# A change to a kernel

A Trainium2 kernel in raw Bass. Each change is traced through the code before it is run; then its result is given, and at the end why.

## The inputs

The reference program's inputs, by name, type and shape:

~~~text
x: float32 [16, 128, 128]
cond_1024: float32 [16, 128]
L0_cond_Wx: float32 [128, 512]
L0_cond_Wh: float32 [128, 512]
L0_cond_b: float32 [512]
L0_attn_Wq: float32 [128, 16, 64]
L0_attn_Wkv_down: float32 [128, 32]
L0_attn_Wk_up: float32 [32, 16, 64]
L0_attn_Wv_up: float32 [32, 16, 64]
L0_attn_Wout: float32 [16, 64, 128]
L0_cond2_Wz: float32 [256, 128]
L0_cond2_bz: float32 [128]
L0_cond2_Wr: float32 [256, 128]
L0_cond2_br: float32 [128]
L0_cond2_Wh: float32 [256, 128]
L0_cond2_bh: float32 [128]
L0_cond2_Wp: float32 [128, 128]
L0_cond2_bp: float32 [128]
L0_ffn_gate_w: float32 [8, 128]
L0_ffn_w1: float32 [8, 128, 512]
L0_ffn_b1: float32 [8, 512]
L0_ffn_w2: float32 [8, 512, 128]
L0_ffn_b2: float32 [8, 128]
~~~

## The kernel

This version passes the check below. Parts that the changes do not touch are left out, as marked.

~~~python
import numpy as np
import concourse.bass as bass
from concourse import mybir
from contextlib import ExitStack
B, T, D = 16, 128, 128
H, HD, LD = 16, 64, 32
E, F = 8, 512
GS = 8
TOK = GS * B
NG = T // GS
TB = 8
NBLK = T // TB
HQ = 4
HG = H // HQ
NU = B // 4
FC = F // 128
NEG = -1.0e30
SH = 256.0
SW = 256.0
SP = SH * SW
W1_STEP = (17, 18, 19, 20, 21, 22, 23, 25)
LAG = 18
LAST = T + LAG
O_S, O_T, O_V, O_P = 2, 4, 5, 9
WARM_END = 30
FOLDS = (3, 4, 5, 6)
NHID = 8
STEPS = LAST + 8
TILES = [[0]] + [[2 * m - 1, 2 * m] for m in range(1, 7)] + [[13], [14], [15]]
NVIS = len(TILES)
UPS_ONE = (0, 0, 1, 1, 2, 2, 3, 3)
UPS_TWO = (30, 31, 32, 33, 38, 39, 40, 41)
FIRST_UP = {0: 30, 7: LAST - 8, 8: LAST - 4, 9: LAST}
DOWNS_TWO = ((34, "A", 0, 0), (34, "B", 0, 1), (35, "A", 1, 0), (35, "B", 1, 1), (36, "A", 2, 0), (36, "B", 2, 1),
             (37, "B", 3, 0), (38, "B", 3, 1), (42, "A", 4, 0), (42, "B", 4, 1), (43, "A", 5, 0), (43, "B", 5, 1),
             (44, "A", 6, 0), (44, "B", 6, 1), (45, "B", 7, 0), (46, "B", 7, 1))
DOWNS_FIRST = ((34, "A"), (34, "B"), (35, "A"), (35, "B"), (36, "A"), (36, "B"), (37, "B"), (38, "B"))
def unit_at(k, o):
    q, u = divmod(k - o, TB)
    return NU * (q - 1) + u if u < NU and 1 <= q <= NBLK else None
def period_at(k):
    q, r = divmod(k - O_P, TB)
    return q - 1 if r == 0 and 1 <= q <= NBLK else None
def latents_at(k):
    return k // GS - 1 if k % GS == 0 and GS <= k <= T else None
def visit_of(i):
    return [(m, tiles.index(i)) for m, tiles in enumerate(TILES) if i in tiles][0]
def route_stages(i):
    at = GS * i + (26 if i < NG - 1 else 25)
    return (at, at + 1, at + 2, at + 3, at + 3) if i > 12 else (at, at + 1, at + 6, at + 8, at + 8)
def down_bank(k, slot):
    return "Y" if slot == "B" else "C" if k % TB in (2, 3) and k < LAST else "V"
def up_tasks():
    tasks = {}
    for m, tiles in enumerate(TILES):
        for e in range(E):
            if len(tiles) == 1:
                tasks.setdefault((FIRST_UP[m] + UPS_ONE[e], e % 2), []).append((m, e, (0, 1, 2, 3)))
            else:
                for half in range(2):
                    tasks.setdefault((2 * TB * m + UPS_TWO[e], half), []).append((m, e, (2 * half, 2 * half + 1)))
    return tasks
def down_groups():
    groups = {}
    for m, tiles in enumerate(TILES):
# ... lines 66 to 70 left out
        else:
            for e in range(E):
                at, slot = DOWNS_FIRST[e] if m == 0 else (FIRST_UP[m] + 4 + e // 2, "AB"[e % 2])
                groups.setdefault((at, slot), []).append((m, e, 0))
    return groups
ROUTES, FIRST, SOFT, PICK, GATES = ({route_stages(i)[n]: i for i in range(NG)} for n in range(5))
UPS = up_tasks()
UP_NO, GELUS = {}, {}
# ... lines 79 to 82 left out
DOWN_AT = down_groups()
ORDER = {}
# ... lines 85 to 87 left out
def gelus_before(k, half=None):
    done = [GELUS[(m, e, h)] for (at, h), ups in UPS.items() if at < k and half in (None, h) for m, e, c in ups]
    return max(done, default=0)
def gelus_of(m, e):
    return max(n for (vm, ve, h), n in GELUS.items() if (vm, ve) == (m, e))
def downs_before(k, bank):
    return max([ORDER[d] + 1 for (at, slot), ds in DOWN_AT.items() if down_bank(at, slot) == bank and at < k for d in ds], default=0)
def count(at, upto):
    return len([k for k in range(upto) if at(k) is not None])
TO_GELU = [k for k, half in UPS if half == 0 and (k - 1, 0) not in UPS]
TO_EXP = [TB + O_S] + [k + 2 for k, half in UPS if half == 0 and (k + 1, 0) not in UPS and k < T]
def startup_fill(k):
    return 0 if k in FOLDS else 2
def slots_used(m, tg):
    return len([n for n in range(m) if n % 3 == m % 3 and tg < len(TILES[n])])
def build(nc, a, out):
    f32 = mybir.dt.float32
    f16 = mybir.dt.float16
    bf16 = mybir.dt.bfloat16
    ALU = mybir.AluOpType
    ACT = mybir.ActivationFunctionType
    AX = mybir.AxisListType
    ctx = ExitStack()
    with ctx:
        def sb(name, shape, dt=f32):
            return ctx.enter_context(nc.sbuf_tensor(name, shape, dt))
        def pb(name, shape, dt=f32):
            return ctx.enter_context(nc.psum_tensor(name, shape, dt))
        def sem(name):
            return ctx.enter_context(nc.semaphore(name))
        ident = sb("ident", [128, 128])
        ident16 = sb("ident16", [128, 128], bf16)
        ind32 = sb("ind32", [128, 512])
        ind = sb("ind", [128, 512], bf16)
        gscale = sb("gscale", [128, 2])
        mask32 = sb("mask32", [128, TB])
        cmask = sb("cmask", [128, 4, TB], bf16)
        bias = sb("bias", [128, 2, 128])
        biasP = sb("biasP", [128, 2, 128], bf16)
        b1 = sb("b1", [128, E, FC])
        b2 = sb("b2", [128, E * D])
        b2P = sb("b2P", [128, E * D], bf16)
        onesP = sb("onesP", [128, 128], bf16)
        still = sb("still", [128, 512], bf16)
        lWx = sb("lWx", [128, 4, 128])
        lWh = sb("lWh", [128, 4, 128])
        lWhi = sb("lWhi", [128, 4, 128], f16)
        lWlo = sb("lWlo", [128, 4, 128], f16)
        Wkvd = sb("Wkvd", [128, HQ, LD])
        Wqkhi = sb("Wqkhi", [128, H * LD], f16)
        Wqklo = sb("Wqklo", [128, H * LD], f16)
        Wkvdhi = sb("Wkvdhi", [128, HQ * LD], f16)
        Wkvdlo = sb("Wkvdlo", [128, HQ * LD], f16)
        Wvo = sb("Wvo", [128, HG, D])
        gWx = sb("gWx", [128, 3, 128])
        gWh = sb("gWh", [128, 3, 128])
        gW1 = sb("gW1", [128, 3, 128])
        gW2 = sb("gW2", [128, 3, 128])
        gWhi = sb("gWhi", [128, 2, 128], f16)
        gWlo = sb("gWlo", [128, 2, 128], f16)
        gWp = sb("gWp", [128, 128])
        gateW = sb("gateW", [128, E])
        tri = sb("tri", [128, E, E])
        w1 = sb("w1", [128, E, F])
        w1hi = sb("w1hi", [128, E, F], f16)
        w1lo = sb("w1lo", [128, E, F], f16)
        w2 = sb("w2", [128, E, FC, D])
        xT = sb("xT", [128, T * B])
        x1T = sb("x1T", [128, T * B])
        h0T = sb("h0T", [128, B])
        hhi = sb("hhi", [128, T + 1, B], f16)
        hlo = sb("hlo", [128, T + 1, B], f16)
        g8 = sb("g8", [128, T + 2, B])
        gp = g8[:, T, :]
        ghi = sb("ghi", [128, T, B], f16)
        glo = sb("glo", [128, T, B], f16)
        lT = sb("lT", [128, 5, B])
        lP = sb("lP", [128, 2, B])
        lC = sb("lC", [128, B])
# ... lines 167 to 173 left out
        latT = sb("latT", [128, B, T])
        lathi = sb("lathi", [128, B, T], f16)
        latlo = sb("latlo", [128, B, T], f16)
        latNhi = sb("latNhi", [128, B, LD + 1], f16)
        latNlo = sb("latNlo", [128, B, LD + 1], f16)
        qh = sb("qh", [128, 2, B, 2, HG, TB], f16)
        qbd = sb("qbd", [128, 2, 4, 2, HQ, 32], f16)
        mx = sb("mx", [128, 2, 4])
        P = sb("P", [128, 2, 4, 128])
        PThi = sb("PThi", [128, 2, 4, 128], f16)
        PTlo = sb("PTlo", [128, 2, 4, 128], f16)
        rs = sb("rs", [128, 4])
        On = sb("On", [128, 4, LD])
        OT = sb("OT", [128, 2, NU, 4, 32])
        hid = sb("hid", [128, NHID, FC, 2 * TOK])
        early = hid[0:HD, :, :, :].rearrange("p s c t -> p (s c t)")
        WqT = early[:, 0:2048].rearrange("p (h d) -> p h d", h=H)
# ... lines 191 to 206 left out
        pL = pb("pL", [128, 4, GS, B])
# ... lines 208 to 219 left out
        loaded_x0 = sem("loaded_x0")
        loaded_x = sem("loaded_x")
        loaded_fold = sem("loaded_fold")
        loaded_att = sem("loaded_att")
# ... lines 224 to 231 left out
        set_lo = sem("set_lo")
        set_lwx = sem("set_lwx")
        fold_qk = sem("fold_qk")
        fold_vo = sem("fold_vo")
        set_qk = sem("set_qk")
        set_qklo = sem("set_qklo")
        set_kvd = sem("set_kvd")
        set_vo = sem("set_vo")
        set_mask = sem("set_mask")
        set_gru = sem("set_gru")
        set_b2 = sem("set_b2")
        set_ones = sem("set_ones")
        set_b2lo = sem("set_b2lo")
        set_w1hi = sem("set_w1hi")
        set_w1 = sem("set_w1")
        l_gates = sem("l_gates")
        l_tanh = sem("l_tanh")
        l_mul = sem("l_mul")
        l_c = sem("l_c")
        l_tc = sem("l_tc")
        l_hi = sem("l_hi")
        l_h = sem("l_h")
        l_lo = sem("l_lo")
        g_rz = sem("g_rz")
        g_tanh = sem("g_tanh")
        g_rh = sem("g_rh")
        g_a = sem("g_a")
        g_cand = sem("g_cand")
        g_c = sem("g_c")
        g_b = sem("g_b")
        g_hi = sem("g_hi")
        g_h = sem("g_h")
        g_lo = sem("g_lo")
        g_prop = sem("g_prop")
        g_p = sem("g_p")
        lat_mm = sem("lat_mm")
        lat_done = sem("lat_done")
        lat_split = sem("lat_split")
        latn_done = sem("latn_done")
        q_mm = sem("q_mm")
        q_hi = sem("q_hi")
        q_lo = sem("q_lo")
        qbd_done = [sem(f"qbd_done{n}") for n in range(2)]
        s_mm = sem("s_mm")
        mx_done = sem("mx_done")
        exp_done = sem("exp_done")
        pt_mm = sem("pt_mm")
        pt_done = sem("pt_done")
        pt_split = sem("pt_split")
        o_mm = sem("o_mm")
        rs_done = sem("rs_done")
        on_done = sem("on_done")
        ot_done = sem("ot_done")
        proj_mm = sem("proj_mm")
        x1_done = sem("x1_done")
        r_mm = sem("r_mm")
        r_copy = sem("r_copy")
        r_th = sem("r_th")
        r_cmp = sem("r_cmp")
        r_rank = sem("r_rank")
        r_ranked = sem("r_ranked")
        route = [sem(f"route{n}") for n in range(2)]
        up_mm = sem("up_mm")
        gelu = sem("gelu")
        down_mm = sem("down_mm")
        acc_done = sem("acc_done")
        stored = [sem(f"stored{n}") for n in range(6)]
        block = ctx.enter_context(nc.Block())
        def whole(t):
            return t[tuple(slice(None) for _ in t.shape)]
        GATE = (slice(0, 3), slice(3, 4))
        HALVES = (0.5, 1.0)
        NCLEAR = 12
        PARTS = (0, 64, 96)
        def S_of(L, n):
            return (pS if n % 2 else pH[0])[:, :].rearrange("p (j t) -> p j t", j=4)[:, :, 0:L]
        V_ = pV[:, 0:256].rearrange("p (j c) -> p j c", j=4)
        def seq(t, p):
            return t[:, :].rearrange("p (t b) -> p t b", b=B)[:, TB * p:TB * (p + 1), :].rearrange("p t b -> p b t")
        def bank_of(k, slot):
            return {"Y": pY, "C": pC, "V": pV}[down_bank(k, slot)]
        def keys(p):
            return TB * (p + 1)
        @block.sync
        def _(sp):
            sp.dma_start(whole(lWh), a["lWh"]).then_inc(loaded_w, 16)
            sp.dma_start(whole(lWx), a["lWx"]).then_inc(loaded_lx, 16)
            sp.wait_ge(cleared, 2)
            for q in PARTS:
# ... lines 321 to 334 left out
            def spread_queries(n):
                p, u = divmod(n, NU)
                if u == 0:
                    sp.wait_ge(q_lo, p + 1)
                if n == 0:
                    sp.wait_ge(cleared, NCLEAR)
                if n >= 2:
                    sp.wait_ge(s_mm, n - 1)
                for q in range(HQ):
                    r = slice(32 * q, 32 * q + 32)
                    sp.dma_start(qbd[r, n % 2, :, :, q, :].rearrange("p j l c -> p (j l) c"),
                                 qh[r, p % 2, 4 * u:4 * u + 4, :, :, :].rearrange("p b l g t -> p (b l) (g t)")).then_inc(qbd_done[n % 2], 16)
            def store(i):
                m, tg = visit_of(i)
                sp.wait_ge(acc_done, ORDER[(m, E - 1, tg)] + 1)
                row = (2 + i) * TOK
                sp.dma_start(out[row:row + TOK, :], acc[:, m % 3, tg, :]).then_inc(stored[2 * (m % 3) + tg], 16)
            for k in range(STEPS + 2):
                n = unit_at(k, O_S)
                if unit_at(k + 1, O_S) is not None and (n is None or n + 1 != unit_at(k + 1, O_S)):
                    spread_queries(unit_at(k + 1, O_S))
                if unit_at(k + 2, O_S) is not None and unit_at(k + 1, O_S) is not None:
                    spread_queries(unit_at(k + 2, O_S))
                for i in range(NG):
                    m, tg = visit_of(i)
                    if (m, E - 1, tg) in DOWN_AT.get((k - 2, "A"), []) + DOWN_AT.get((k - 2, "B"), []):
# ... lines 361 to 367 left out
        def _(pool):
# ... lines 369 to 371 left out
            pool.memset(whole(lT), 0.0).then_inc(cleared, 1)
            pool.memset(whole(b2), 0.0).then_inc(cleared, 1)
            pool.memset(whole(P), 0.0).then_inc(cleared, 1)
            pool.memset(whole(qbd), 0.0).then_inc(cleared, 1)
            pool.wait_ge(loaded_i, 3 * 16)
            pool.tensor_copy(whole(ind), whole(ind32)).then_inc(set_ind, 1)
            pool.wait_ge(set_bias, 6)
            pool.memset(whole(lathi), 0.0).then_inc(cleared, 1)
            pool.memset(whole(latlo), 0.0).then_inc(cleared, 1)
            pool.memset(latNhi[:, :, LD:LD + 1], 1.0).then_inc(cleared, 1)
            pool.memset(latNlo[:, :, LD:LD + 1], 0.0).then_inc(cleared, 1)
            pool.memset(g8[:, T + 1, :], SH / 2).then_inc(cleared, 1)
            assert NCLEAR == 12
            pool.memset(whole(onesP), 0.0).then_inc(set_ones, 1)
            pool.wait_ge(set_ones, 1)
            for q in PARTS:
                pool.memset(onesP[q:q + 1, :], 1.0).then_inc(set_ones, 1)
            pool.wait_ge(set_ones, 4)
            def split_latents(G):
                c = slice(GS * G, GS * G + GS)
                pool.wait_ge(lat_done, G + 1)
                pool.tensor_copy(lathi[:, :, c], latT[:, :, c]).then_inc(lat_split, 1)
                pool.wait_ge(lat_split, 2 * G + 1)
                pool.tensor_tensor(latlo[:, :, c], latT[:, :, c], lathi[:, :, c], ALU.subtract).then_inc(lat_split, 1)
                pool.wait_ge(lat_split, 2 * G + 2)
            def rank_experts(n):
                e, g = eq[:, n % 2, :, :], gt[:, n % 2, :, :]
                pool.wait_ge(r_cmp, 2 * n + 1)
                pool.tensor_tensor(e, e, tri[:, :, :], ALU.mult).then_inc(r_rank, 1)
                pool.wait_ge(r_cmp, 2 * n + 2)
                pool.wait_ge(r_rank, 2 * n + 1)
                pool.tensor_tensor(g, g, e, ALU.add).then_inc(r_rank, 1)
                pool.wait_ge(r_rank, 2 * n + 2)
            for k in range(STEPS):
                if latents_at(k) is not None:
                    split_latents(latents_at(k))
                if k in FIRST:
                    rank_experts(FIRST[k])
        @block.tensor
        def _(pe):
            def mm(o, lhsT, rhs, start=False, stop=True):
                return nc.tensor.matmul(o, lhsT=lhsT, rhs=rhs, start=start, stop=stop, skip_group_check=True)
            def flat(t):
                return t.rearrange("p a b -> p (a b)")
            def keep_warm(k, n):
                if k == 8:
                    pe.wait_ge(set_vo, 1)
                for _ in range(n):
                    mm((pY if k < 8 else pH[1])[:, :], still[:, 0:128], still[:, :], start=True)
            def l_fill(G):
                if G:
                    pe.wait_ge(l_tanh, GS * G)
                mm(pL[:, :, :, :].rearrange("p g s b -> p (g s b)"), biasP[:, 0, :], ind[:, :], start=True)
                if G == 0:
                    pe.wait_ge(set_lwx, 2)
                    pe.wait_ge(loaded_x0, 16)
                if G == 1:
                    pe.wait_ge(loaded_x, 16)
                for g in range(4):
                    mm(pL[:, g, :, :].rearrange("p s b -> p (s b)"), lWx[:, g, :], xT[:, G * TOK:(G + 1) * TOK])
            def l_step(t):
                s = t % GS
                if t:
                    pe.wait_ge(l_hi, t)
                for g in range(4):
                    mm(pL[:, g, s, :], lWhi[:, g, :], hhi[:, t, :])
                    mm(pL[:, g, s, :], lWlo[:, g, :], hhi[:, t, :])
                if t:
                    pe.wait_ge(l_lo, t)
                for g in range(4):
                    last = mm(pL[:, g, s, :], lWhi[:, g, :], hlo[:, t, :])
                last.then_inc(l_gates, 1)
            def lat_q(G, k):
                hi, lo = (flat(t[:, GS * G + 1:GS * G + GS + 1, :]) for t in (hhi, hlo))
                pe.wait_ge(l_lo, GS * G + GS)
                if G == 0:
                    pe.wait_ge(set_kvd, 2)
                    pe.wait_ge(set_qk, 1)
                    pe.wait_ge(set_qklo, 1)
                before = [ORDER[d] for (j, slot), ds in DOWN_AT.items() if slot == "B" and j < k for d in ds]
                if downs_before(k, "Y"):
                    pe.wait_ge(acc_done, downs_before(k, "Y"))
                if G:
                    pe.wait_ge(lat_done, G)
                M = pY[:, 3 * TOK:4 * TOK]
                mm(M, Wkvdhi[:, :], hi, start=True)
                mm(M, Wkvdhi[:, :], lo)
                mm(M, Wkvdlo[:, :], hi).then_inc(lat_mm, 1)
                if count(lambda j: unit_at(j, O_T), k):
                    pe.wait_ge(pt_split, count(lambda j: unit_at(j, O_T), k))
                for g in range(HG):
                    Y, heads = pC[:, TOK * g:TOK * (g + 1)], slice(128 * g, 128 * (g + 1))
                    mm(Y, Wqkhi[:, heads], hi, start=True)
                    mm(Y, Wqkhi[:, heads], lo)
                    last = mm(Y, Wqklo[:, heads], hi)
                last.then_inc(q_mm, 1)
            def scores(n, k):
                p, u = divmod(n, NU)
# ... lines 470 to 482 left out
                for j in range(4):
                    b = 4 * u + j
                    S = S4[:, j, :]
                    mm(S, flat(qbd[:, n % 2, j, 0, :, :]), lathi[:, b, 0:L])
                    mm(S, flat(qbd[:, n % 2, j, 0, :, :]), latlo[:, b, 0:L])
                    last = mm(S, flat(qbd[:, n % 2, j, 1, :, :]), lathi[:, b, 0:L])
                last.then_inc(s_mm, 1)
            def turn_probs(n, k):
                pe.wait_ge(exp_done, 4 * (n + 1))
                pe.wait_ge(q_lo, n // NU + 1)
                if n:
                    pe.wait_ge(pt_split, n)
                if downs_before(k, "C"):
                    pe.wait_ge(acc_done, downs_before(k, "C"))
                for j in range(4):
                    last = nc.tensor.transpose(pC[:, 128 * j:128 * (j + 1)], P[:, n % 2, j, :], ident[:, :])
                last.then_inc(pt_mm, 1)
            def copied(k):
                routed = len([j for j in ROUTES if j < k])
                if routed:
                    pe.wait_ge(r_copy, 2 * routed)
            def values(n, k):
# ... lines 505 to 512 left out
                for j in range(4):
# ... lines 514 to 516 left out
                    last = mm(V_[:, j, 0:LD + 1], PTlo[:, n % 2, j, :], latNhi[:, b, :])
                last.then_inc(o_mm, 1)
            def project(p):
                pe.wait_ge(ot_done, NU * (p + 1))
                if p == 0:
                    pe.wait_ge(set_vo, 1)
                else:
                    pe.wait_ge(x1_done, p)
                pe.wait_ge(exp_done, 4 * NU * (p + 1))
                for g in range(HG):
                    o = OT[:, p % 2, :, :, TB * g:TB * (g + 1)].rearrange("p u j t -> p (u j) t")
                    last = mm(pS[:, 0:TOK], Wvo[:, g, :], o, start=(g == 0))
                last.then_inc(proj_mm, 1)
            def g_fill(G):
                if G == 0:
                    pe.wait_ge(set_gru, 8)
                    pe.wait_ge(set_gbias, 6)
                else:
                    pe.wait_ge(g_c, GS * G)
                pe.wait_ge(x1_done, G + 1)
                mm(pG[:, :, :, :].rearrange("p g s b -> p (g s b)"), biasP[:, 1, :], ind[:, :], start=True)
                for g in range(3):
                    mm(pG[:, g, :, :].rearrange("p s b -> p (s b)"), gWx[:, g, :], x1T[:, G * TOK:(G + 1) * TOK])
            def g_step(t):
# ... lines 541 to 545 left out
                else:
# ... lines 547 to 551 left out
                    for g in range(2):
                        last = mm(pG[:, g, s, :], gWhi[:, g, :], glo[:, t - 1, :])
                last.then_inc(g_rz, 1)
            def g_candidate(t):
                pe.wait_ge(g_rh, t + 1)
                W = gW1 if t % 4 == 0 else gW2
                mm(pG[:, 2, t % GS, :], W[:, 2, :], gRZ[:, 0, :]).then_inc(g_cand, 1)
            def g_propagate(t):
                pe.wait_ge(g_h, t + 1)
                mm(pG[:, 3, (t + 1) % GS, :], gWp[:, :], g8[:, t, :]).then_inc(g_prop, 1)
            def route_x(n, k):
                pe.wait_ge(g_h, GS * (n + 1))
                copied(k)
                pe.wait_ge(on_done, count(lambda j: unit_at(j, O_V), k + 1))
                if downs_before(k + 1, "V"):
                    pe.wait_ge(acc_done, downs_before(k + 1, "V"))
                mm(pV[:, 256:256 + E], flat(g8[:, GS * n:GS * (n + 1), :]), gateW[:, :], start=True)
                nc.tensor.transpose(pV[:, 384:512], x1T[:, n * TOK:(n + 1) * TOK], ident[:, :]).then_inc(r_mm, 1)
            def expert_up(m, e, half, chunks, k):
                if UP_NO[(m, e, half)] == 0:
                    pe.wait_ge(set_w1, E)
                tiles = TILES[m]
                W = len(tiles) * TOK
                pe.wait_ge(g_lo, GS * (tiles[-1] + 1))
                if gelus_before(k, half):
                    pe.wait_ge(gelu, gelus_before(k, half))
# ... lines 578 to 580 left out
                for at, c in enumerate(chunks):
# ... lines 582 to 584 left out
                    last = mm(Y, w1lo[:, e, cols], hi)
                last.then_inc(up_mm, 1)
            def experts_down(k, slot):
                for at, (m, e, tg) in enumerate(DOWN_AT[(k, slot)]):
# ... lines 589 to 604 left out
                    Y = bank_of(k, slot)[:, D * at:D * (at + 1)]
                    mm(Y, onesP[:, :], b2P[:, D * e:D * (e + 1)], start=(at == 0))
                    for c in range(FC):
                        last = mm(Y, hid[:, e % NHID, c, TOK * tg:TOK * (tg + 1)], w2[:, e, c, :])
                    last.then_inc(down_mm, 1)
            pe.wait_ge(set_still, 1)
            keep_warm(0, 20)
# ... lines 612 to 616 left out
            for k in range(STEPS):
# ... lines 618 to 659 left out
                if k in (3, 4):
                    pe.wait_ge(loaded_fold, 4 * 16)
                    for h in range(8 * (k - 3), 8 * (k - 2)):
                        last = mm(pH[0][:, LD * h:LD * (h + 1)], WqT[:, h, :], WkT[:, h, :], start=(h % 8 == 0))
                    last.then_inc(fold_qk, 1)
                if k in (5, 6):
                    for h in range(8 * (k - 5), 8 * (k - 4)):
                        q, hg = h % HQ, h // HQ
                        last = mm(pH[1][32 * q:32 * q + 32, D * hg:D * (hg + 1)], WvT[:, h, :], Wout[:, h, :], start=True)
                    last.then_inc(fold_vo, 1)
                if k < WARM_END:
                    keep_warm(k, startup_fill(k))
# ... lines 672 to 676 left out
        def _(act):
            A = nc.scalar.activation
            act.dma_start(whole(h0T), a["h0T"]).then_inc(loaded_h, 16)
            act.dma_start(xT[:, 0:TOK], a["xT"][:, 0:TOK]).then_inc(loaded_x0, 16)
            act.wait_ge(cleared, 3)
            for q in PARTS:
                act.dma_start(ind32[q:q + 4, :], a["ind"][0:4, :]).then_inc(loaded_i, 16)
            act.wait_ge(loaded_w, 16)
            for g, half in zip(GATE, HALVES):
                A(lWhi[:, g, :], lWh[:, g, :], ACT.Copy, scale=half * SW).then_inc(set_hi, 1)
            act.wait_ge(loaded_h, 16)
            A(hhi[:, 0, :], h0T[:, :], ACT.Copy, scale=SH).then_inc(set_hi, 1)
            act.wait_ge(loaded_lx, 16)
            for g, half in zip(GATE, HALVES):
                A(lWx[:, g, :], lWx[:, g, :], ACT.Copy, scale=half * SP).then_inc(set_lwx, 1)
            act.dma_start(xT[:, TOK:], a["xT"][:, TOK:]).then_inc(loaded_x, 16)
            act.wait_ge(cleared, 4)
            act.wait_ge(set_still, 1)
            def setup(k):
                if k == 4:
                    act.wait_ge(loaded_att, 3 * 16)
                    A(Wkvdhi[:, :], Wkvd[:, :, :].rearrange("p q c -> p (q c)"), ACT.Copy, scale=SW).then_inc(set_kvd, 1)
                    A(ident16[:, :], ident[:, :], ACT.Copy).then_inc(set_mask, 1)
                if k == 6:
                    act.wait_ge(fold_qk, 2)
                    A(Wqkhi[:, :], pH[0][:, :], ACT.Copy, scale=SW / HD ** 0.5).then_inc(set_qk, 1)
                if k == 7:
                    act.wait_ge(fold_vo, 2)
                    A(Wvo[:, :, :].rearrange("p g d -> p (g d)"), pH[1][:, :], ACT.Copy).then_inc(set_vo, 1)
                if k == 9:
                    act.wait_ge(loaded_gru, 4 * 16)
                    A(gW1[:, :, :], gWh[:, :, :], ACT.Copy, scale=0.5 * SP).then_inc(set_gru, 1)
                if k == 10:
                    A(gW2[:, :, :], gWh[:, :, :], ACT.Copy, scale=0.5 * SW).then_inc(set_gru, 1)
                if k == 13:
                    A(gWx[:, 0:2, :], gWx[:, 0:2, :], ACT.Copy, scale=0.5 * SP).then_inc(set_gru, 1)
                    A(gWx[:, 2, :], gWx[:, 2, :], ACT.Copy, scale=SP).then_inc(set_gru, 1)
                if k == 15:
                    A(gWp[:, :], gWp[:, :], ACT.Copy, scale=SW).then_inc(set_gru, 1)
                    A(gateW[:, :], gateW[:, :], ACT.Copy, scale=1.0 / SH).then_inc(set_gru, 1)
                    act.wait_ge(set_gru, 2)
                    A(gWhi[:, :, :], gW2[:, 0:2, :], ACT.Copy).then_inc(set_gru, 1)
                if k in (26, 27):
                    c = slice(512 * (k - 26), 512 * (k - 25))
                    act.wait_ge(loaded_b2, 3 * 16)
                    A(b2P[:, c], b2[:, c], ACT.Copy).then_inc(set_b2, 1)
                if k in (28, 29):
                    c = slice(512 * (k - 28), 512 * (k - 27))
                    act.wait_ge(set_b2lo, k - 27)
                    A(b2P[64:128, c], b2[64:128, c], ACT.Copy).then_inc(set_b2, 1)
                if k in (30, 31):
                    c = slice(512 * (k - 30), 512 * (k - 29))
                    act.wait_ge(set_b2lo, k - 27)
                    A(b2P[96:128, c], b2[96:128, c], ACT.Copy).then_inc(set_b2, 1)
                if k in W1_STEP:
                    e = W1_STEP.index(k)
                    act.wait_ge(loaded_moe, 4 * 16)
                    A(w1hi[:, e, :], w1[:, e, :], ACT.Copy, scale=SW).then_inc(set_w1hi, 1)
                if k == 12:
                    act.wait_ge(loaded_h, 16)
                    A(gp, h0T[:, :], ACT.Copy).then_inc(g_p, 1)
            def q_copy(p):
                act.wait_ge(q_mm, p + 1)
                if p >= 2:
                    for half in range(2):
                        act.wait_ge(qbd_done[half], 16 * HQ * NU // 2 * (p - 1))
                A(qh[:, p % 2, :, 0, :, :], pC[:, :].rearrange("p (g s b) -> p b g s", g=HG, b=B),
                  ACT.Copy, scale=1.0 / SP).then_inc(q_hi, 1)
            def exps(n):
                L = keys(n // NU)
                act.wait_ge(mx_done, n + 1)
                if n == 0:
                    act.wait_ge(cleared, NCLEAR)
                if n >= 2:
                    act.wait_ge(pt_mm, n - 1)
                for j in range(4):
                    A(P[:, n % 2, j, 0:L], S_of(L, n)[:, j, :], ACT.Exp, bias=mx[:, n % 2, j:j + 1]).then_inc(exp_done, 1)
            def pt_copy(n):
                act.wait_ge(pt_mm, n + 1)
                if n >= 2:
                    act.wait_ge(o_mm, n - 1)
                A(PThi[:, n % 2, :, :].rearrange("p j q -> p (j q)"), pC[:, :], ACT.Copy, scale=SH).then_inc(pt_done, 1)
            def activate(m, e, half, chunks):
                n = UP_NO[(m, e, half)]
                act.wait_ge(up_mm, n + 1)
                if n == 0:
                    act.wait_ge(loaded_moe, 4 * 16)
                if m:
                    act.wait_ge(down_mm, max(ORDER[(m - 1, e, tg)] for tg in range(len(TILES[m - 1]))) + 1)
                W = TOK * len(TILES[m])
                for at, c in enumerate(chunks):
                    A(hid[:, e % NHID, c, 0:W], pH[half][:, W * at:W * (at + 1)], ACT.Gelu,
                      bias=b1[:, e, c:c + 1], scale=1.0 / SP).then_inc(gelu, 1)
            for k in range(STEPS):
                t, g = k, k - LAG
                if 0 <= g < T:
                    act.wait_ge(g_rz, g + 1)
                    A(gT[:, :, :], pG[:, 0:2, g % GS, :], ACT.Tanh, scale=1.0 / SP).then_inc(g_tanh, 1)
                if k >= LAG:
                    setup(k)
# ... lines 777 to 786 left out
                if 0 <= g < T:
                    act.wait_ge(g_cand, g + 1)
                    A(gC[:, :], pG[:, 2, g % GS, :], ACT.Tanh, scale=1.0 / SP).then_inc(g_c, 1)
                if t < T:
                    act.wait_ge(l_gates, t + 1)
                    A(lT[:, 0:4, :], pL[:, :, t % GS, :], ACT.Tanh, scale=1.0 / SP).then_inc(l_tanh, 1)
                if unit_at(k, O_T) is not None and not early and k >= LAG:
                    pt_copy(unit_at(k, O_T))
# ... lines 795 to 799 left out
                if 0 <= g < T - 1 and g % 4 == 3:
                    act.wait_ge(g_prop, g // 4 + 1)
                    A(gp, pG[:, 3, (g + 1) % GS, :], ACT.Tanh, scale=1.0 / SP).then_inc(g_p, 1)
                if t < T:
                    act.wait_ge(l_c, t + 1)
                    A(lC[:, :], lT[:, 4, :], ACT.Tanh, scale=0.5).then_inc(l_tc, 1)
                if unit_at(k, O_T) is not None and k < LAG:
                    pt_copy(unit_at(k, O_T))
# ... lines 808 to 820 left out
        def _(dve):
            V = nc.vector
            V.memset(whole(still), 0.0).then_inc(set_still, 1)
            V.memset(latNhi[:, :, 0:LD], 0.0)
            V.memset(latNlo[:, :, 0:LD], 0.0)
            def split_bias(n, at):
                done = set_bias if n == 0 else set_gbias
                col, P32, Pq = gscale[:, n:n + 1], bias[:, n, :], biasP[:, n, :]
                if at == 0:
                    V.tensor_scalar(P32, P32, col, None, ALU.mult).then_inc(done, 1)
                elif at % 2 == 1:
                    q = (0, 64, 96)[at // 2]
                    dve.wait_ge(done, at)
                    V.tensor_copy(Pq[q:128, :], P32[q:128, :]).then_inc(done, 1)
                else:
                    q = (64, 96)[at // 2 - 1]
                    dve.wait_ge(done, at)
                    V.tensor_tensor(P32[q:128, :], P32[q:128, :], Pq[q:128, :], ALU.subtract).then_inc(done, 1)
            dve.wait_ge(set_hi, 3)
            for g, half in zip(GATE, HALVES):
                last = V.scalar_tensor_tensor(lWlo[:, g, :], lWh[:, g, :], half * SW, lWhi[:, g, :], ALU.mult, ALU.subtract)
            last.then_inc(set_lo, 1)
            V.scalar_tensor_tensor(hlo[:, 0, :], h0T[:, :], SH, hhi[:, 0, :], ALU.mult, ALU.subtract).then_inc(set_lo, 1)
            dve.wait_ge(loaded_b, 6 * 16)
            for at in range(6):
                split_bias(0, at)
            def setup(k):
                if k < 6:
                    split_bias(1, k)
                if k == 7:
                    dve.wait_ge(set_kvd, 1)
                    V.scalar_tensor_tensor(Wkvdlo[:, :], Wkvd[:, :, :].rearrange("p q c -> p (q c)"), SW, Wkvdhi[:, :],
                                           ALU.mult, ALU.subtract).then_inc(set_kvd, 1)
                    dve.wait_ge(set_qk, 1)
                    V.scalar_tensor_tensor(Wqklo[:, :], pH[0][:, :], SW / HD ** 0.5, Wqkhi[:, :],
                                           ALU.mult, ALU.subtract).then_inc(set_qklo, 1)
                if k == 16:
                    dve.wait_ge(set_gru, 7)
                    V.tensor_tensor(gWlo[:, :, :], gW2[:, 0:2, :], gWhi[:, :, :], ALU.subtract).then_inc(set_gru, 1)
                if k == 8:
                    V.tensor_copy(cmask[:, :, :], mask32[:, :].unsqueeze(1).to_broadcast([128, 4, TB])).then_inc(set_mask, 1)
            def lat_copy(G):
                dve.wait_ge(lat_mm, G + 1)
                if G == 0:
                    dve.wait_ge(cleared, NCLEAR)
                V.tensor_scalar(latT[:, :, GS * G:GS * G + GS], pY[:, 3 * TOK:4 * TOK].rearrange("p (s b) -> p b s", b=B),
                                1.0 / SP, None, ALU.mult).then_inc(lat_done, 1)
            def q_rest(p):
                dve.wait_ge(q_hi, p + 1)
                V.scalar_tensor_tensor(qh[:, p % 2, :, 1, :, :],
                                       pC[:, :].rearrange("p (g s b) -> p b g s", g=HG, b=B), 1.0 / SP,
                                       qh[:, p % 2, :, 0, :, :], ALU.mult, ALU.subtract).then_inc(q_lo, 1)
            def turn_latents(p, whole_t, turned):
                j = p // 4
                rows = slice(32 * j, 32 * j + 32)
                dve.wait_ge(lat_split, 2 * (p + 1))
                if p:
                    dve.wait_ge(o_mm, NU * p)
                V.transpose(turned[rows, :, 0:LD], whole_t[rows, :, 32 * j:32 * j + 32]).then_inc(latn_done, 1)
            def maximum(n):
                dve.wait_ge(s_mm, n + 1)
                if n >= 2:
                    dve.wait_ge(exp_done, 4 * (n - 1))
                V.tensor_reduce(mx[:, n % 2, :], S_of(keys(n // NU), n), AX.X, ALU.max, negate=True).then_inc(mx_done, 1)
            def pt_rest(n):
                dve.wait_ge(pt_done, n + 1)
                if n >= 2:
                    dve.wait_ge(o_mm, n - 1)
                V.scalar_tensor_tensor(PTlo[:, n % 2, :, :].rearrange("p j q -> p (j q)"), pC[:, :], SH,
                                       PThi[:, n % 2, :, :].rearrange("p j q -> p (j q)"), ALU.mult, ALU.subtract).then_inc(pt_split, 1)
            def invert(n):
                dve.wait_ge(o_mm, n + 1)
                V.reciprocal(rs[:, :].unsqueeze(2), V_[:, :, LD:LD + 1]).then_inc(rs_done, 1)
            def normalise(n):
                dve.wait_ge(rs_done, n + 1)
                V.tensor_tensor(On[:, :, :], V_[:, :, 0:LD], rs[:, :].unsqueeze(2).to_broadcast([128, 4, LD]),
                                ALU.mult).then_inc(on_done, 1)
            def turn_values(n):
                p, u = divmod(n, NU)
                dve.wait_ge(on_done, n + 1)
                if p >= 2:
                    dve.wait_ge(proj_mm, p - 1)
                V.transpose(OT[:, p % 2, u, :, :], On[:, :, :]).then_inc(ot_done, 1)
            def add_x(p):
                dve.wait_ge(proj_mm, p + 1)
                if p == 0:
                    dve.wait_ge(loaded_x, 16)
                    dve.wait_ge(loaded_x0, 16)
                V.tensor_tensor(seq(x1T, p), pS[:, 0:TOK].rearrange("p (b t) -> p b t", b=B), seq(xT, p),
                                ALU.add).then_inc(x1_done, 1)
            def route_copy(n):
                m, tg = visit_of(n)
                h = n % 2
                dve.wait_ge(r_mm, n + 1)
                V.tensor_scalar(lg[:, h, :], pV[:, 256:256 + E], 0.5, None, ALU.mult).then_inc(r_copy, 1)
                if slots_used(m, tg):
                    dve.wait_ge(stored[2 * (m % 3) + tg], 16 * slots_used(m, tg))
                V.tensor_copy(acc[:, m % 3, tg, :], pV[:, 384:512]).then_inc(r_copy, 1)
            def route_first(n):
                h, at = n % 2, 10 * (n // 2)
                dve.wait_ge(r_copy, 2 * n + 1)
                V.tensor_reduce(lmax[:, h, :], lg[:, h, :], AX.X, ALU.max, negate=True).then_inc(route[h], 1)
                li, lj = lg[:, h, :].unsqueeze(2).to_broadcast([128, E, E]), lg[:, h, :].unsqueeze(1).to_broadcast([128, E, E])
                V.tensor_tensor(eq[:, h, :, :], lj, li, ALU.is_equal).then_inc(r_cmp, 1)
                V.tensor_tensor(gt[:, h, :, :], lj, li, ALU.is_gt).then_inc(r_cmp, 1)
            def route_soft(n):
                h, at = n % 2, 10 * (n // 2)
                dve.wait_ge(r_th, n + 1)
                V.tensor_scalar(den[:, h, :], th[:, h, :], -1.0, 1.0, ALU.mult, ALU.add).then_inc(route[h], 1)
                dve.wait_ge(route[h], at + 2)
                V.reciprocal(den[:, h, :], den[:, h, :]).then_inc(route[h], 1)
                dve.wait_ge(route[h], at + 3)
                V.scalar_tensor_tensor(ex[:, h, :], th[:, h, :], 1.0, den[:, h, :], ALU.add, ALU.mult).then_inc(route[h], 1)
            def route_pick(n):
                h, at = n % 2, 10 * (n // 2)
                dve.wait_ge(route[h], at + 4)
                V.tensor_reduce(sums[:, h, 0:1], ex[:, h, :], AX.X, ALU.add).then_inc(route[h], 1)
                dve.wait_ge(r_rank, 2 * n + 2)
                V.tensor_reduce(rank[:, h, :], gt[:, h, :, :], AX.X, ALU.add).then_inc(r_ranked, 1)
                dve.wait_ge(r_ranked, n + 1)
                V.scalar_tensor_tensor(picked[:, h, :], rank[:, h, :], 2.0, ex[:, h, :], ALU.is_lt, ALU.mult).then_inc(route[h], 1)
                dve.wait_ge(route[h], at + 6)
                V.tensor_reduce(sums[:, h, 1:2], picked[:, h, :], AX.X, ALU.add).then_inc(route[h], 1)
            def route_gates(n):
                m, tg = visit_of(n)
                h, at = n % 2, 10 * (n // 2)
                dve.wait_ge(route[h], at + 7)
                V.scalar_tensor_tensor(sums[:, h, 2:3], sums[:, h, 0:1], 1.0e-9, sums[:, h, 1:2], ALU.mult, ALU.add).then_inc(route[h], 1)
                dve.wait_ge(route[h], at + 8)
                V.reciprocal(sums[:, h, 3:4], sums[:, h, 2:3]).then_inc(route[h], 1)
                dve.wait_ge(route[h], at + 9)
                V.tensor_scalar(gates[:, m % 3, tg, :], picked[:, h, :], sums[:, h, 3:4], None, ALU.mult).then_inc(route[h], 1)
            def combine(k, slot):
                dve.wait_ge(down_mm, ORDER[DOWN_AT[(k, slot)][-1]] + 1)
                for at, (m, e, tg) in enumerate(DOWN_AT[(k, slot)]):
                    if e == 0:
                        i = TILES[m][tg]
                        dve.wait_ge(route[i % 2], 10 * (i // 2 + 1))
                        dve.wait_ge(r_copy, 2 * (i + 1))
                    else:
                        dve.wait_ge(acc_done, ORDER[(m, e - 1, tg)] + 1)
                    V.scalar_tensor_tensor(acc[:, m % 3, tg, :], bank_of(k, slot)[:, D * at:D * (at + 1)], gates[:, m % 3, tg, e:e + 1],
                                           acc[:, m % 3, tg, :], ALU.mult, ALU.add).then_inc(acc_done, 1)
            def attention_out(n):
                normalise(n)
                turn_values(n)
# ... lines 967 to 983 left out
            def setup_late(k):
                if k in (27, 28):
                    c = slice(512 * (k - 27), 512 * (k - 26))
                    dve.wait_ge(set_b2, k - 26)
                    V.tensor_tensor(b2[64:128, c], b2[64:128, c], b2P[64:128, c], ALU.subtract).then_inc(set_b2lo, 1)
                if k in (29, 30):
                    c = slice(512 * (k - 29), 512 * (k - 28))
                    dve.wait_ge(set_b2, k - 26)
                    V.tensor_tensor(b2[96:128, c], b2[96:128, c], b2P[96:128, c], ALU.subtract).then_inc(set_b2lo, 1)
                if k - 1 in W1_STEP:
                    e = W1_STEP.index(k - 1)
                    dve.wait_ge(set_w1hi, e + 1)
                    V.scalar_tensor_tensor(w1lo[:, e, :], w1[:, e, :], SW, w1hi[:, e, :], ALU.mult, ALU.subtract).then_inc(set_w1, 1)
            def after_latents(k):
                setup_late(k)
                if latents_at(k) is not None:
                    lat_copy(latents_at(k))
                if latents_at(k - 1) is not None:
                    q_rest(latents_at(k - 1))
                if period_at(k) is not None:
                    add_x(period_at(k))
            for k in range(STEPS):
                t, g = k, k - LAG
                if 0 <= g < T:
# ... lines 1008 to 1010 left out
                    V.scalar_tensor_tensor(gRZ[:, :, :], gT[:, :, :], 1.0, g8[:, at:last + 1:last - at, :],
                                           ALU.add, ALU.mult).then_inc(g_rh, 1)
                    V.scalar_tensor_tensor(gA[:, :], gT[:, 1, :], -1.0, prev, ALU.add, ALU.mult).then_inc(g_a, 1)
                if (k - 1, "B") in DOWN_AT:
                    combine(k - 1, "B")
# ... lines 1016 to 1030 left out
                if 0 <= g < T:
                    dve.wait_ge(g_c, g + 1)
                    V.tensor_tensor(gB[:, :], gRZ[:, 1, :], gC[:, :], ALU.mult).then_inc(g_b, 1)
                    dve.wait_ge(g_b, g + 1)
                    keep = -SH / 2 if g % 4 == 0 else -0.5
                    V.scalar_tensor_tensor(ghi[:, g, :], gA[:, :], keep, gB[:, :], ALU.mult, ALU.add).then_inc(g_hi, 1)
                    V.scalar_tensor_tensor(g8[:, g, :], gA[:, :], keep, gB[:, :], ALU.mult, ALU.add).then_inc(g_h, 1)
                    dve.wait_ge(g_h, g + 1)
                    V.tensor_tensor(glo[:, g, :], g8[:, g, :], ghi[:, g, :], ALU.subtract).then_inc(g_lo, 1)
                if t < T:
                    dve.wait_ge(l_tanh, t + 1)
                    V.scalar_tensor_tensor(lP[:, :, :], lT[:, 0:2, :], 1.0, lT[:, 3:5, :], ALU.add, ALU.mult).then_inc(l_mul, 1)
                    V.tensor_scalar(oK[:, :], lT[:, 2, :], SH / 2, SH / 2, ALU.mult, ALU.add)
                if unit_at(k, O_V) is not None and (k < LAG or k % TB):
                    invert(unit_at(k, O_V))
                if t < T:
                    dve.wait_ge(l_mul, t + 1)
                    V.scalar_tensor_tensor(lT[:, 4, :], lP[:, 1, :], 0.5, lP[:, 0, :], ALU.mult, ALU.add).then_inc(l_c, 1)
                if k >= LAG:
                    between(k)
                if t < T:
                    dve.wait_ge(l_tc, t + 1)
                    V.tensor_tensor(hhi[:, t + 1, :], oK[:, :], lC[:, :], ALU.mult).then_inc(l_hi, 1)
                    V.tensor_tensor(hfull[:, :], oK[:, :], lC[:, :], ALU.mult).then_inc(l_h, 1)
                    dve.wait_ge(l_h, t + 1)
                    V.tensor_tensor(hlo[:, t + 1, :], hfull[:, :], hhi[:, t + 1, :], ALU.subtract).then_inc(l_lo, 1)
                if k < LAG:
                    after_latents(k)
# ... lines 1059 to 1061 left out
def kernel(**inputs):
# ... lines 1063 to 1098 left out
    for name, v in arrays.items():
        v = np.ascontiguousarray(v)
        given[f"in_{name}"] = v
        aps[name] = nc.dram_tensor(f"in_{name}", v.shape, mybir.dt.from_np(v.dtype), kind="ExternalInput").ap()
    out = nc.dram_tensor("out", ((NG + 2) * TOK, D), mybir.dt.float32, kind="ExternalOutput").ap()
# ... lines 1104 to 1108 left out
~~~

## The check

Each version is built for the chip and then run in the instruction-level simulator with its race detector on. The run must end, and the outputs must be finite and agree with the reference within bounds. A version can fail by a data race, a semaphore race, a deadlock, NaN or inf, wrong values, a read of memory that it has not written, or a refusal by the build. The simulator fills memory that was never written with NaN and refuses most reads of bytes that still belong to an earlier tile.

## Change 1, to the kernel above

~~~diff
--- before.py
+++ after.py
@@ -130,6 +130,10 @@
         onesP = sb("onesP", [128, 128], bf16)
         still = sb("still", [128, 512], bf16)
         lWx = sb("lWx", [128, 4, 128])
+        lWxhi = sb("lWxhi", [128, 4, 128], f16)
+        lWxlo = sb("lWxlo", [128, 4, 128], f16)
+        xhi = sb("xhi", [128, 2, TOK], f16)
+        xlo = sb("xlo", [128, 2, TOK], f16)
         lWh = sb("lWh", [128, 4, 128])
         lWhi = sb("lWhi", [128, 4, 128], f16)
         lWlo = sb("lWlo", [128, 4, 128], f16)
@@ -267,6 +271,10 @@
         lat_mm = sem("lat_mm")
         lat_done = sem("lat_done")
         lat_split = sem("lat_split")
+        x_split = sem("x_split")
+        set_lwxhi = sem("set_lwxhi")
+        set_lwxlo = sem("set_lwxlo")
+        l_filled = sem("l_filled")
         latn_done = sem("latn_done")
         q_mm = sem("q_mm")
         q_hi = sem("q_hi")
@@ -402,9 +410,20 @@
                 pool.wait_ge(r_rank, 2 * n + 1)
                 pool.tensor_tensor(g, g, e, ALU.add).then_inc(r_rank, 1)
                 pool.wait_ge(r_rank, 2 * n + 2)
+            def split_x(G):
+                c = slice(G * TOK, (G + 1) * TOK)
+                if G == 3:
+                    pool.wait_ge(loaded_x, 16)
+                if G >= 5:
+                    pool.wait_ge(l_filled, G - 4)
+                pool.tensor_scalar(xhi[:, G % 2, :], xT[:, c], SH, None, ALU.mult).then_inc(x_split, 1)
+                pool.wait_ge(x_split, 2 * (G - 3) + 1)
+                pool.scalar_tensor_tensor(xlo[:, G % 2, :], xT[:, c], SH, xhi[:, G % 2, :], ALU.mult, ALU.subtract).then_inc(x_split, 1)
             for k in range(STEPS):
                 if latents_at(k) is not None:
                     split_latents(latents_at(k))
+                if k % GS == 4 and 3 <= k // GS + 1 < NG:
+                    split_x(k // GS + 1)
                 if k in FIRST:
                     rank_experts(FIRST[k])
         @block.tensor
@@ -427,8 +446,19 @@
                     pe.wait_ge(loaded_x0, 16)
                 if G == 1:
                     pe.wait_ge(loaded_x, 16)
-                for g in range(4):
-                    mm(pL[:, g, :, :].rearrange("p s b -> p (s b)"), lWx[:, g, :], xT[:, G * TOK:(G + 1) * TOK])
+                if G < 3:
+                    for g in range(4):
+                        mm(pL[:, g, :, :].rearrange("p s b -> p (s b)"), lWx[:, g, :], xT[:, G * TOK:(G + 1) * TOK])
+                else:
+                    pe.wait_ge(x_split, 2 * (G - 2))
+                    if G == 3:
+                        pe.wait_ge(set_lwxlo, 1)
+                    for g in range(4):
+                        X = pL[:, g, :, :].rearrange("p s b -> p (s b)")
+                        mm(X, lWxhi[:, g, :], xhi[:, G % 2, :])
+                        mm(X, lWxlo[:, g, :], xhi[:, G % 2, :])
+                        last = mm(X, lWxhi[:, g, :], xlo[:, G % 2, :])
+                    last.then_inc(l_filled, 1)
             def l_step(t):
                 s = t % GS
                 if t:
@@ -732,6 +762,9 @@
                     e = W1_STEP.index(k)
                     act.wait_ge(loaded_moe, 4 * 16)
                     A(w1hi[:, e, :], w1[:, e, :], ACT.Copy, scale=SW).then_inc(set_w1hi, 1)
+                if k == 14:
+                    act.wait_ge(set_lwx, 2)
+                    A(lWxhi[:, :, :], lWx[:, :, :], ACT.Copy, scale=SW / SP).then_inc(set_lwxhi, 1)
                 if k == 12:
                     act.wait_ge(loaded_h, 16)
                     A(gp, h0T[:, :], ACT.Copy).then_inc(g_p, 1)
@@ -854,6 +887,9 @@
                     dve.wait_ge(set_qk, 1)
                     V.scalar_tensor_tensor(Wqklo[:, :], pH[0][:, :], SW / HD ** 0.5, Wqkhi[:, :],
                                            ALU.mult, ALU.subtract).then_inc(set_qklo, 1)
+                if k == 15:
+                    dve.wait_ge(set_lwxhi, 1)
+                    V.scalar_tensor_tensor(lWxlo[:, :, :], lWx[:, :, :], SW / SP, lWxhi[:, :, :], ALU.mult, ALU.subtract).then_inc(set_lwxlo, 1)
                 if k == 16:
                     dve.wait_ge(set_gru, 7)
                     V.tensor_tensor(gWlo[:, :, :], gW2[:, 0:2, :], gWhi[:, :, :], ALU.subtract).then_inc(set_gru, 1)
~~~

### Trace

1. Hunks, in order.
 - SBUF: `lWxhi`, `lWxlo` [128,4,128] f16; `xhi`, `xlo` [128,2,TOK] f16.
 - Semaphores: `x_split`, `set_lwxhi`, `set_lwxlo`, `l_filled`.
 - Pool: new `split_x(G)`, reading `xT` and writing `xhi`/`xlo` slot G%2, called at k%8==4 for G from 3 to 15.
 - PE, `l_fill`: G<3 keeps the float32 products; G>=3 waits for `x_split`, issues three f16 products per gate into `pL`, and increments `l_filled`.
 - ACT, `setup(14)`: writes `lWxhi` from `lWx`.
 - DVE, `setup(15)`: writes `lWxlo` from `lWx` and `lWxhi`.

2. Space. The additions are 1024+1024+512+512 = 3072 bytes per partition. The printed tensors up to `hid` come to about 195,448 bytes. `acc`, `gates`, `eq`, `gt` and the small step tiles are declared in left-out lines; their uses suggest about 5.3 KB, for roughly 200,700 before the change and 203,800 after. The Trainium skill's SBUF page gives about 208 KiB usable, or 212,992 bytes. About 9 KB would remain. The total cannot be formed exactly, but nothing printed exceeds the limit. Four more semaphores bring the printed list to about a hundred, below the 256 on the core, of which some are reserved.

3. Weight scale. `lWx` is scaled in place by `half * SP` before it is used. `A(lWxhi..., scale=SW / SP)` divides by 256, leaving W·half·SW. `xhi` is x·SH. Their product has factor half·SW·SH = half·SP, the same scale that the float32 path and the bias have, and that `scale=1.0 / SP` removes. Does any term go missing? The terms are hi·hi, lo·hi and hi·lo; only lo·lo is dropped, about 2^-22 relative. `l_step` accepts the same loss for the recurrent product. Multiplication by 256 keeps ordinary inputs inside the f16 range. The numbers hold.

4. Who orders `lWxhi`? ACT runs `act.wait_ge(set_lwx, 2)`; both in-place scalings increment that, so the read of `lWx` follows complete writes. PE reads `lWx` for G=0..2 at the same time, which is read against read. DVE waits `set_lwxhi` 1 and then reads `lWx` and `lWxhi`; the ACT wait carries the `lWx` order to DVE. PE waits `set_lwxlo` 1 at G=3, which covers `lWxlo` directly and `lWxhi` through DVE's wait. Later groups follow on the same PE queue.

5. Are `setup(14)` and `setup(15)` reached? The ACT call for k<LAG and the DVE call are in left-out lines. The neighbouring branches k==12, 13, 15 on ACT and k==8, 16 on DVE feed semaphores that later waits require, such as `set_gru` 8, so both ranges are called. DVE at 15 waits for ACT at 14, a forward step without a cycle.

6. `x_split` counts.
 - G=3, at k=20: `tensor_scalar` makes 1; the wait is for 2·0+1 = 1; the subtraction makes 2. PE waits 2·(3-2) = 2.
 - G=4, at k=28: 3, wait 3, then 4; PE waits 4.
 - G=9, at k=68: 13, wait 13, then 14; PE waits 14.
 - G=15, at k=116: 25, wait 25, then 26; PE waits 26.
 The last k with the condition is 116; k=124 gives G=16, excluded by `< NG`. All groups from 3 to 15 are made exactly once.

7. Could a wait be met by the wrong increments? All increments of `x_split` come from Pool. `split_x` has no closing wait on its second instruction, unlike `split_latents`. So is G=4's wait for 3 ambiguous? It needs three increments from one engine's FIFO queue; the third belongs to G=4's first instruction. The GPSIMD page warns that consecutive Pool instructions are no barrier between Q7 cores, but an instruction signals only when all eight are done, and each core takes its instructions in order. Hence increment 3 cannot precede increment 2. The read of `xhi` after its write is additionally guarded by that same wait.

8. Slot reuse. G=5 rewrites slot 1, last read by PE in fill 3. `pool.wait_ge(l_filled, G - 4)` is 1, and fill 3 makes 1. G=6 waits 2, made by fill 4. G=15 waits 11; fill 13 is the eleventh. The increment sits on the final matmul, and the TensorE page says matmuls complete in program order, so all twelve reads are covered. Pool's own earlier read of `xhi` by the subtraction and its earlier write of `xlo` are also covered: PE passed `x_split` 2 before making `l_filled` 1. G=3 and G=4 need no wait, since their slots are fresh.

9. Input arrival. G=3 reads `xT` columns 384 to 511, inside the `xT[:, TOK:]` transfer, and `pool.wait_ge(loaded_x, 16)` takes the full count. Later groups come after it on Pool. Nothing printed writes `xT` again. `loaded_x` has one transfer, so no partial count from another DMA can meet the wait.

10. Can Pool be late enough to close a cycle? Ahead of `split_x(4)` at k=28 stand `split_latents(2)` at 24, waiting `lat_done` 3, and `rank_experts(0)` at 27, waiting for `r_cmp` from DVE at 27. Fill 4 is needed only for LSTM steps from 32, given its wait `l_tanh` 32. The routed group 0 depends on GRU outputs up to g=7, that is k=25. Nothing in that chain needs fill 4. For G=5, at k=36, Pool needs fill 3, which needs `l_tanh` 24 and `split_x(3)`, both behind it. At G=15, k=116, fill 13 belongs to k near 104. No cycle is found. The exact place of `l_fill` in the PE loop is left out, but its wait order bounds it.

11. PSUM. The biased fill still opens the `pL` bank with `start=True` over all 512 columns; the new products accumulate without start on bits just set. All outputs are [128,128] inside one bank, with stationary [128,128] and moving [128,128] f16, the dtype pair already used by `l_step`. ACT reads of the previous group are cleared by `l_tanh`.

12. Legality on Pool. `tensor_scalar` and `scalar_tensor_tensor` are new on this engine; their operands are all SBUF, so the ban on PSUM does not bite. The subtraction mixes float32, f16 and f16 output, and `split_latents` has the same mix through `tensor_tensor`. The Trainium skill does not say whether Pool takes `scalar_tensor_tensor`; no printed rule forbids it. This remains the one open doubt.

13. Weighing. No fault is established. The riskiest new access is the rewrite of `xhi`/`xlo` slot G%2 while PE may still read the older group, and `pool.wait_ge(l_filled, G - 4)` closes it. The remaining danger is a refusal of the Pool instruction form, with unseen SBUF use behind it. The forecast is a pass.

Verdict before the run: it passes the check (chance of passing: 80 in 100).

### Result

The version was refused by the build.

~~~text
ValueError: I-489: Engine Pool is invalid for TensorScalarPtr instruction. Must be DVE. A scalar_tensor_tensor runs only on the Vector engine (DVE), and the compiler refuses the program. Use nc.vector.scalar_tensor_tensor
  line 1140, in kernel: build(nc, aps, out)
  line 375, in build: @block.gpsimd
  line 426, in _: split_x(k // GS + 1)
  line 421, in split_x: pool.scalar_tensor_tensor(xlo[:, G % 2, :], xT[:, c], SH, xhi[:, G % 2, :], ALU.mult, ALU.subtract).then_inc(x_split, 1)
~~~

## Trying a fix

The build's I-489 rejects `pool.scalar_tensor_tensor(xlo...)` in `split_x`: that form runs only on the Vector engine. Step 12 left this as an open doubt and did not establish it. The line computes x·SH − xhi in one instruction, and the change introduced it on Pool. It is the only such call on Pool; the others in the change and the kernel use `V`. A repair that stays on Pool must supply the rounded product's residue with accepted Pool forms. A float32 scratch `xs` holding x·SH lets `tensor_tensor` subtract `xhi`, as `split_latents` does, and keeps the work on Pool. Three increments per group then move the waits to 3·(G−3)+2 and 3·(G−2). The single scratch also gets a closing wait before its next rewrite.

~~~diff
--- before.py
+++ after.py
@@ -135,4 +135,5 @@
         xhi = sb("xhi", [128, 2, TOK], f16)
         xlo = sb("xlo", [128, 2, TOK], f16)
+        xs = sb("xs", [128, TOK])
         lWh = sb("lWh", [128, 4, 128])
         lWhi = sb("lWhi", [128, 4, 128], f16)
@@ -417,7 +418,9 @@
                 if G >= 5:
                     pool.wait_ge(l_filled, G - 4)
+                pool.tensor_scalar(xs[:, :], xT[:, c], SH, None, ALU.mult).then_inc(x_split, 1)
                 pool.tensor_scalar(xhi[:, G % 2, :], xT[:, c], SH, None, ALU.mult).then_inc(x_split, 1)
-                pool.wait_ge(x_split, 2 * (G - 3) + 1)
-                pool.scalar_tensor_tensor(xlo[:, G % 2, :], xT[:, c], SH, xhi[:, G % 2, :], ALU.mult, ALU.subtract).then_inc(x_split, 1)
+                pool.wait_ge(x_split, 3 * (G - 3) + 2)
+                pool.tensor_tensor(xlo[:, G % 2, :], xs[:, :], xhi[:, G % 2, :], ALU.subtract).then_inc(x_split, 1)
+                pool.wait_ge(x_split, 3 * (G - 2))
             for k in range(STEPS):
                 if latents_at(k) is not None:
@@ -451,5 +454,5 @@
                         mm(pL[:, g, :, :].rearrange("p s b -> p (s b)"), lWx[:, g, :], xT[:, G * TOK:(G + 1) * TOK])
                 else:
-                    pe.wait_ge(x_split, 2 * (G - 2))
+                    pe.wait_ge(x_split, 3 * (G - 2))
                     if G == 3:
                         pe.wait_ge(set_lwxlo, 1)
~~~

The rejected form is gone, and the subtraction uses the mix of types already present in `split_latents`. Multiplying by 256 is exact for ordinary values, so the residue is unchanged. At G=3 the waits are 2 and 3; at G=15 they are 38 and 39, matching thirteen groups of three. The scratch adds 512 bytes per partition, likely inside the estimated room. The remaining risk is a fault hidden by the refusal: a left-out setup call, space, or a race over the new slots. Chance of passing: 84 in 100.

The patched version passed the check.

The pass confirms that Pool takes `tensor_scalar` and `tensor_tensor` here and that counts of three per group hold in the simulator; the patched version was not run on a chip. The patch cures the fault for the check and keeps the split on Pool, at the cost of one more instruction and 512 bytes per partition. No run tested the closing wait alone, so its need is not proven. Issuing the fused form from `nc.vector`, as the message advises, is another place to mend, untested.

## Why change 1 failed

The deciding rule is that the engine must accept the opcode, whatever its operands, counts and order; here it comes from the message. Before the change, every printed `scalar_tensor_tensor` was issued as `V.scalar_tensor_tensor`, and the same kind of residue in `split_latents` was formed on Pool by `tensor_tensor`.

On a chip. The build refuses this version, so no program exists and nothing reaches a chip.

The trace in hindsight. Step 12 reached the right instruction and then let it go: "no printed rule forbids it. This remains the one open doubt." It took the absence of a printed ban as room for a pass, and checked only the operands' memory and dtypes. The printed code gave a hint. In the printed lines before the change, Pool's compute instructions are only `memset`, `tensor_copy` and `tensor_tensor`. That shows an untried form, not the rule itself. The new `tensor_scalar` on Pool was equally untried and proved legal, so absence alone did not separate the two.

Step 13 named refusal of the Pool instruction as the remaining danger, yet ranked slot reuse as the riskiest access, and its forecast of a pass was wrong. Step 12 also likened the mix of dtypes to `split_latents`, which says nothing about the fused opcode. The counts in steps 6 and 8 recount correctly for the failing version. The patched version keeps the `l_filled` waits of step 8 and moves those on `x_split` from two increments per group to three.

To carry over. When a change issues an instruction on an engine that does not issue it elsewhere in the kernel, check that the engine accepts that opcode, separately from its operands. By the message, `scalar_tensor_tensor` runs only on the Vector engine; on Pool, two `tensor_scalar` instructions followed by a waited `tensor_tensor` built and passed here.
